# A change to a kernel

A Trainium2 kernel in raw Bass. Each change is traced through the code before it is run; then its result is given, and at the end why.

## The inputs

The reference program's inputs, by name, type and shape:

~~~text
L0_attn_x: float32 [2, 1024, 512]
L0_attn_log_decay: float32 [16]
L0_attn_Wq: float32 [512, 512]
L0_attn_Wk: float32 [512, 512]
L0_attn_Wv: float32 [512, 512]
L0_attn_Wo: float32 [512, 512]
L0_attn_Wg1: float32 [512, 32]
L0_attn_Wg2: float32 [32, 512]
L0_attn_norm_w: float32 [512]
L0_ffn_W1: float32 [2048, 512]
L0_ffn_W2: float32 [512, 2048]
L0_ffn_W3: float32 [2048, 512]
L1_attn_z: float32 [4, 512, 512]
L1_attn_W_bc: float32 [128, 512]
L1_attn_W_dt: float32 [512, 64]
L1_attn_b_dt: float32 [512]
L1_attn_A_log: float32 [512, 32]
L1_attn_D_param: float32 [512]
L1_ffn_w_gate_up: float32 [4096, 512]
L1_ffn_w_down: float32 [512, 2048]
~~~

## The kernel

This version passes the check below. Parts that the changes do not touch are left out, as marked.

~~~python
from contextlib import ExitStack
import concourse.bass as bass
from concourse import mybir
F32 = mybir.dt.float32
F32R = mybir.dt.float32r
BF16 = mybir.dt.bfloat16
ALU = mybir.AluOpType
ACT = mybir.ActivationFunctionType
P = 128
D = 512
KD = D // P
BATCH, SEQ = 2, 1024
TOK = BATCH * SEQ
TT = 512
NT = TOK // TT
TILES_PER_SEQ = SEQ // TT
HID = 2048
NH, HD = 16, 32
HPT = P // HD
CH = 128
CPT = TT // CH
NS = 32
RK = 64
# ... lines 24 to 27 left out
C_ID, C_MEAN, C_HEAD, C_HAD, C_DIFF, C_MASK, C_POS, C_BD = (i * P for i in range(8))
C_REV = 8 * P
C_M1, C_M2, C_EPS = C_REV + 1, C_REV + 2, C_REV + 3
# ... lines 31 to 33 left out
class Prog:
    def __init__(self, nc, ctx):
        self.nc, self.ctx = nc, ctx
    def sb(self, name, shape, dt=F32):
        return self.ctx.enter_context(self.nc.sbuf_tensor(name, shape, dt))
    def ps(self, name, shape, dt=F32):
        return self.ctx.enter_context(self.nc.psum_tensor(name, shape, dt))
    def sem(self, name):
        return self.nc.alloc_semaphore(name)
# ... lines 43 to 46 left out
def hadamard_phase(nc, const, w2n, aw_hi, aw_lo, w2h, cn, aw, x_dram, x, s_x):
    NC = HID // P
    STAGES = NC.bit_length() - 1
# ... lines 50 to 62 left out
        last = bufs[STAGES % 2]
# ... lines 64 to 66 left out
            def _(sp):
                sp.dma_start(a[:, :, :], w2n).then_inc(s_w2, 16)
                sp.dma_start(const[:, :], cn).then_inc(s_const, 16)
                for t in range(NT):
                    sp.dma_start(x[:, :, t * TT:(t + 1) * TT], x_dram[:, :, t * TT:(t + 1) * TT]).then_inc(s_x[t], 16)
                for i in range(4):
                    sp.wait_ge(s_lo, i)
                    sp.dma_start(aw_raw[:, 0], aw[i]).then_inc(s_aw, 16)
                for c in range(0, NC, 4):
                    sp.wait_ge(s_ev, c + 4)
                    sp.dma_start(w2h[:, c:c + 4, :], other[:, c:c + 4, :]).then_inc(s_out, 16)
                sp.wait_ge(s_out, 16 * (NC // 4))
            @block.vector
            def _(dve):
                dve.wait_ge(s_w2, 16)
                for s in range(STAGES):
                    h = 1 << s
                    src = bufs[s % 2][:, :, :].rearrange("p (g two h) d -> p g two (h d)", two=2, h=h)
                    dst = bufs[(s + 1) % 2][:, :, :].rearrange("p (g two h) d -> p g two (h d)", two=2, h=h)
                    if s:
                        dve.wait_ge(s_stage, 2 * s)
                    dve.tensor_tensor(dst[:, :, 0], src[:, :, 0], src[:, :, 1], ALU.add).then_inc(s_stage, 1)
                    dve.tensor_tensor(dst[:, :, 1], src[:, :, 0], src[:, :, 1], ALU.subtract).then_inc(s_stage, 1)
            @block.tensor
            def _(pe):
                pe.wait_ge(s_stage, 2 * STAGES)
                pe.wait_ge(s_const, 16)
                for c in range(NC):
                    if c >= 4:
                        pe.wait_ge(s_ev, c - 3)
                    pe.matmul(acc[:, c % 4], const[:, C_HAD:C_HAD + P], last[:, c, :]).then_inc(s_mm, 1)
            @block.scalar
            def _(act):
                for i in range(4):
                    act.wait_ge(s_aw, 16 * (i + 1))
                    act.copy(aw_hi[:, i], aw_raw[:, 0]).then_inc(s_hi, 1)
                for c in range(NC):
                    act.wait_ge(s_mm, c + 1)
                    act.mul(other[:, c, :], acc[:, c % 4], float(HID) ** -0.5).then_inc(s_ev, 1)
            @block.gpsimd
            def _(pool):
                for i in range(4):
                    pool.wait_ge(s_hi, i + 1)
                    pool.tensor_tensor(aw_lo[:, i], aw_raw[:, 0], aw_hi[:, i].bitcast(F32), ALU.subtract)\
                        .then_inc(s_lo, 1)
def attention_phase(nc, const, x, s_x, aw_hi, aw_lo, ld_tok, ld_feat, ld_cols, wg1_d, wg2_d, nw_d):
    with ExitStack() as ctx:
# ... lines 114 to 133 left out
        st = p.sb("state", [P, KD, CH])
# ... lines 135 to 144 left out
        s_dexp, s_dm = p.sem("decay_exp"), p.sem("decay_masked")
        s_xh, s_xl = p.sem("attn_xh"), p.sem("attn_xl")
        s_pj = p.sem("proj_done")
        s_at, s_dt = p.sem("proj_taken_by_act"), p.sem("proj_taken_by_dve")
# ... lines 149 to 161 left out
        TPS = TILES_PER_SEQ
# ... lines 163 to 166 left out
        with nc.Block() as block:
            @block.sync
            def _(sp):
                sp.dma_start(ldt, ld_tok).then_inc(s_sm, 16)
                sp.dma_start(ldf, ld_feat).then_inc(s_sm, 16)
                sp.dma_start(nw, nw_d).then_inc(s_sm, 16)
                sp.dma_start(kdec[:, :], ld_cols).then_inc(s_sm, 16)
                sp.dma_start(wg1[:, :, :], wg1_d).then_inc(s_sm, 16)
                sp.dma_start(wg2[:, :], wg2_d).then_inc(s_sm, 16)
            @block.tensor
            def _(pe):
                pe.wait_ge(s_sm, 96)
                def tile(b, u):
# ... lines 180 to 186 left out
                    def project(name, w, m):
                        out = bank(at[name] + m)
                        for k in range(KD):
                            mm = three_passes(pe, out, aw_hi[:, w, k, m * P:(m + 1) * P],
                                              aw_lo[:, w, k, m * P:(m + 1) * P],
                                              xh[:, k, :], xl[:, k, :], k == 0, k == KD - 1)
                        mm.then_inc(s_pj, 1)
# ... lines 194 to 198 left out
                    for c in range(CPT):
                        out = bank(at["v"] + c)
                        cs = slice(c * CH, (c + 1) * CH)
                        for k in range(KD):
                            mm = three_passes(pe, out, xh[:, k, cs], xl[:, k, cs],
# ... lines 204 to 206 left out
                    for k in range(KD):
                        mm = pe.matmul(g1_ps, wg1[:, k, :], x[:, k, bass.ts(t, TT)],
# ... lines 209 to 215 left out
                    for c in range(CPT):
                        out = bank(at["kT"] + c)
                        for m in range(KD):
                            mm = pe.transpose(out[:, m * P:(m + 1) * P], kT[:, m, c * CH:(c + 1) * CH],
                                              const[:, C_ID:C_ID + P])
                        mm.then_inc(s_pj, 1)
                    for c in range(CPT):
                        n = CPT * t + c
                        cs = slice(c * CH, (c + 1) * CH)
                        for j in range(HPT):
                            r = slice(j * HD, (j + 1) * HD)
                            pe.wait_ge(s_pr, HPT * n)
                            for m in range(KD):
                                mm = pe.matmul(scores[:, j, m, :], kT[r, m, cs], qT[r, m, cs])
# ... lines 230 to 238 left out
                        for m in range(KD):
                            mm = pe.matmul(u_ps[:, m, :], kd[:, c, m * P:(m + 1) * P], v[:, c, m * P:(m + 1) * P])
                        mm.then_inc(s_u, 1)
                        for j in range(HPT):
                            pe.wait_ge(s_pr, HPT * n + j + 1)
                            for m in range(KD):
                                h = m * HPT + j
                                mm = pe.matmul(o_ps[j * HD:(j + 1) * HD, m, :], v[:, c, h * HD:(h + 1) * HD],
# ... lines 247 to 260 left out
            def _(act):
                act.wait_ge(s_sm, 96)
                for j in range(HPT):
                    for m in range(KD):
                        h = m * HPT + j
                        act.activation(dmask[:, j, m, :], const[:, C_DIFF:C_DIFF + P], ACT.Exp,
                                       scale=ldt[:, h:h + 1]).then_inc(s_dexp, 1)
                for m in range(KD):
                    act.activation(qdec[:, m, :], const[:, C_POS:C_POS + P], ACT.Exp,
                                   scale=ldf[:, m:m + 1]).then_inc(s_dexp, 1)
                act.activation(kdec[:, :], kdec[:, :], ACT.Exp,
                               scale=const[:, C_REV:C_REV + 1]).then_inc(s_dexp, 1)
# ... lines 273 to 275 left out
                with act.Fori(0, NT) as t:
# ... lines 277 to 291 left out
                    for m in range(KD):
# ... lines 293 to 295 left out
                        act.activation(sd[:, m % 2], proj[:, (at["norm"] + m) % 2], ACT.Sqrt,
                                       bias=const[:, C_EPS:C_EPS + 1]).then_inc(s_at, 1)
# ... lines 298 to 300 left out
            def _(dve):
# ... lines 302 to 358 left out
                with dve.Fori(0, BATCH) as b:
                    dve.wait_ge(s_st, (SEQ // CH + 1) * b)
                    dve.memset(st[:, :, :], 0.0).then_inc(s_st, 1)
                    with dve.Fori(0, TPS) as u:
                        tile(b, u)
def layernorm_phase(nc, const, tag, x, xh=None, xl=None, out=None):
    with ExitStack() as ctx:
# ... lines 366 to 371 left out
        s_m, s_c, s_q, s_v, s_s, s_r, s_x, s_h, s_l, s_o = (p.sem(f"{tag}_{n}") for n in (
            "mean", "centred", "squares", "var", "sd", "rstd", "x", "hi", "lo", "stored"))
        with nc.Block() as block:
            def tiles(eng, stages):
                with eng.Fori(0, NT // 2) as i:
                    for stage in stages:
                        for s in range(2):
                            stage(2 * i + s, s, 2 * i)
            @block.tensor
            def _(pe):
                def means(t, s, done):
                    pe.wait_ge(s_c, done)
                    for k in range(KD):
                        mm = pe.matmul(mean[:, s], const[:, C_MEAN:C_MEAN + P], x[:, k, bass.ts(t, TT)],
                                       start=(k == 0), stop=(k == KD - 1))
                    mm.then_inc(s_m, 1)
                def variances(t, s, done):
                    pe.wait_ge(s_q, t + 1)
                    pe.wait_ge(s_s, done)
                    for k in range(KD):
                        mm = pe.matmul(var[:, s], const[:, C_MEAN:C_MEAN + P], sq[:, s, k, :],
                                       start=(k == 0), stop=(k == KD - 1))
                    mm.then_inc(s_v, 1)
                tiles(pe, [means, variances])
            @block.vector
            def _(dve):
                def centre(t, s, done):
                    dve.wait_ge(s_m, t + 1)
                    dve.wait_ge(s_x, done)
                    dve.wait_ge(s_q, done)
                    dve.tensor_tensor(xc[:, s], x[:, :, bass.ts(t, TT)],
                                      mean[:, s].unsqueeze(1).to_broadcast([P, KD, TT]),
                                      ALU.subtract).then_inc(s_c, 1)
                def scale(t, s, done):
                    dve.wait_ge(s_s, t + 1)
                    dve.reciprocal(sd[:, s], sd[:, s]).then_inc(s_r, 1)
                    dve.wait_ge(s_r, t + 1)
                    dve.tensor_tensor(x[:, :, bass.ts(t, TT)], xc[:, s],
                                      sd[:, s].unsqueeze(1).to_broadcast([P, KD, TT]), ALU.mult).then_inc(s_x, 1)
                tiles(dve, [centre, scale])
            @block.scalar
            def _(act):
                def square(t, s, done):
                    act.wait_ge(s_c, t + 1)
                    act.wait_ge(s_v, done)
                    act.activation(sq[:, s], xc[:, s], ACT.Square).then_inc(s_q, 1)
                def root(t, s, done):
                    act.wait_ge(s_v, t + 1)
                    act.wait_ge(s_x, done)
                    act.activation(sd[:, s], var[:, s], ACT.Sqrt, bias=const[:, C_EPS:C_EPS + 1]).then_inc(s_s, 1)
                def high(t, s, done):
                    act.wait_ge(s_x, t + 1)
                    act.copy(xh[:, :, bass.ts(t, TT)], x[:, :, bass.ts(t, TT)]).then_inc(s_h, 1)
                tiles(act, [square, root] + ([high] if xh is not None else []))
            if xh is not None:
                @block.gpsimd
                def _(pool):
                    with pool.Fori(0, NT) as t:
                        pool.wait_ge(s_h, t + 1)
                        pool.tensor_tensor(xl[:, :, bass.ts(t, TT)], x[:, :, bass.ts(t, TT)],
                                           xh[:, :, bass.ts(t, TT)].bitcast(F32), ALU.subtract).then_inc(s_l, 1)
            if out is not None:
                @block.sync
                def _(sp):
                    with sp.Fori(0, NT) as t:
                        sp.wait_ge(s_x, t + 1)
                        sp.dma_start(out[:, :, bass.ts(t, TT)], x[:, :, bass.ts(t, TT)]).then_inc(s_o, 16)
                    sp.wait_ge(s_o, 16 * NT)
def ffn_phase(nc, tag, x, xh, xl, w13_d, w2_d):
    with ExitStack() as ctx:
# ... lines 442 to 455 left out
        s_raw, s_wh, s_wl = (p.sem(f"{tag}_{n}") for n in ("w_in", "w_hi", "w_lo"))
        s_gu, s_s, s_h, s_hh, s_hl, s_y, s_add = (p.sem(f"{tag}_{n}") for n in (
            "gate_up_done", "silu_done", "h_done", "h_hi", "h_lo", "y_done", "y_added"))
        NQ = NT * HC
        with nc.Block() as block:
            @block.sync
            def _(sp):
                with sp.Fori(0, NG) as g:
                    sp.wait_ge(s_wl, 2 * g)
                    sp.dma_start(raw13[:, :, :, :].rearrange("p a k n -> p (a k n)"), w13_d[:, g, :]).then_inc(s_raw, 16)
                    sp.dma_start(raw2[:, :, :].rearrange("p c d -> p (c d)"), w2_d[:, g, :]).then_inc(s_raw, 16)
            @block.gpsimd
            def _(pool):
                with pool.Fori(0, NG // 2) as gp:
                    for slot in range(2):
                        g = gp * 2 + slot
                        pool.wait_ge(s_wh, 2 * g + 2)
                        pool.tensor_tensor(w13l[:, slot], raw13[:, :, :, :], w13h[:, slot].bitcast(F32),
                                           ALU.subtract).then_inc(s_wl, 1)
                        pool.tensor_tensor(w2l[:, slot], raw2[:, :, :], w2h[:, slot].bitcast(F32),
                                           ALU.subtract).then_inc(s_wl, 1)
            @block.tensor
            def _(pe):
                def gate_up(g, t, c, slot):
                    q = (g * NT + t) * HC + c
                    pe.wait_ge(s_h, q + 1)
                    for a, out in ((0, gate), (1, up)):
                        for k in range(KD):
                            cs = slice(c * P, (c + 1) * P)
                            mm = three_passes(pe, out[:, c], w13h[:, slot, a, k, cs], w13l[:, slot, a, k, cs],
                                              xh[:, k, bass.ts(t, TT)], xl[:, k, bass.ts(t, TT)],
                                              k == 0, k == KD - 1)
                    mm.then_inc(s_gu, 1)
                def down(g, t, c, slot):
                    q = (g * NT + t) * HC + c
                    pe.wait_ge(s_hl, q + 1)
                    if c == 0:
                        pe.wait_ge(s_add, g * NT + t)
                    for m in range(KD):
                        ms = slice(m * P, (m + 1) * P)
                        mm = three_passes(pe, y[:, m], w2h[:, slot, c, ms], w2l[:, slot, c, ms],
                                          hh[:, c], hl[:, c], c == 0, c == HC - 1)
                    mm.then_inc(s_y, 1)
                def tile(g, t, slot, before):
                    gate_up(g, t, 0, slot)
                    if before is not None:
                        down(*before)
                    gate_up(g, t, 1, slot)
                    down(g, t, 0, slot)
# ... lines 505 to 517 left out
            def _(act):
                def split(g, slot):
                    act.wait_ge(s_raw, 32 * g + 32)
                    act.wait_ge(s_y, HC + NQ * (g - 1) if not isinstance(g, int) or g else 0)
                    act.copy(w13h[:, slot], raw13[:, :, :, :]).then_inc(s_wh, 1)
                    act.copy(w2h[:, slot], raw2[:, :, :]).then_inc(s_wh, 1)
                def tile(g, t):
                    for c in range(HC):
                        q = (g * NT + t) * HC + c
                        act.wait_ge(s_gu, q + 1)
                        act.wait_ge(s_h, q + 1)
                        act.activation(sg[:, c], gate[:, c], ACT.Silu).then_inc(s_s, 1)
                        act.wait_ge(s_h, q + HC + 1)
                        act.wait_ge(s_y, q + 1)
                        act.copy(hh[:, c], h[:, c]).then_inc(s_hh, 1)
# ... lines 533 to 540 left out
                split(0, 0)
                with act.Fori(0, NG // 2 - 1) as gp:
                    groups(gp, False)
                groups(NG // 2 - 1, True)
            @block.vector
            def _(dve):
                dve.sem_inc(s_h, HC)
                dve.sem_inc(s_y, HC)
                def hidden(g, t, c):
                    q = (g * NT + t) * HC + c
                    dve.wait_ge(s_s, q + 1)
                    dve.tensor_tensor(h[:, c], sg[:, c], up[:, c], ALU.mult).then_inc(s_h, 1)
                    dve.wait_ge(s_h, q + HC + 1)
                    dve.wait_ge(s_hh, q + 1)
                    dve.wait_ge(s_y, q + 1)
                    dve.tensor_tensor(hl[:, c], h[:, c], hh[:, c].bitcast(F32), ALU.subtract).then_inc(s_hl, 1)
                def add(g, t):
                    dve.wait_ge(s_y, HC + (g * NT + t + 1) * HC)
                    dve.tensor_tensor(x[:, :, bass.ts(t, TT)], x[:, :, bass.ts(t, TT)], y[:, :, :],
                                      ALU.add).then_inc(s_add, 1)
                def tile(g, t, before):
                    hidden(g, t, 0)
                    if before is not None:
                        dve.wait_ge(s_add, before[0] * NT + before[1])
                        add(*before)
                    hidden(g, t, 1)
                def groups(gp, first):
                    for slot in range(2):
                        g = gp * 2 + slot
                        tile(g, 0, None if first and slot == 0 else (g - 1, NT - 1))
                        with dve.Fori(1, NT) as t:
                            tile(g, t, (g, t - 1))
                groups(0, True)
# ... lines 574 to 790 stand in the diff
    s_x = [nc.alloc_semaphore(f"x_in{t}") for t in range(NT)]
    with ExitStack() as ctx:
        p = Prog(nc, ctx)
        const = p.sb("const", [P, CW])
        x = p.sb("x", [P, KD, TOK])
        with ExitStack() as attn:
            q = Prog(nc, attn)
            aw_hi = q.sb("attn_w_hi_sb", [P, 4, KD, D], F32R)
            aw_lo = q.sb("attn_w_lo_sb", [P, 4, KD, D], F32R)
            hadamard_phase(nc, const, w2n, aw_hi, aw_lo, w2h, cn, aw, x_d, x, s_x)
            attention_phase(nc, const, x, s_x, aw_hi, aw_lo, ld_tok, ld_feat, ld_cols, wg1_d, wg2_d, nw_d)
        with ExitStack() as parts:
            q = Prog(nc, parts)
            xh, xl = q.sb("x_hi0", [P, KD, TOK], F32R), q.sb("x_lo0", [P, KD, TOK], F32R)
# ... lines 805 to 811 stand in the diff
            layernorm_phase(nc, const, "ln2", x, xh, xl)
            ffn_phase(nc, "ffn1", x, xh, xl, w13b, w2b)
        layernorm_phase(nc, const, "ln3", x, out=out)
def kernel(**inputs):
    import ml_dtypes
    import numpy as np
    import concourse.bacc as bacc
    from concourse.bass_utils import run_bass_kernel_spmd
    def rows(w):
        return np.ascontiguousarray(w.reshape(w.shape[0] // P, P, w.shape[1]).transpose(1, 0, 2))
    def grouped(w1t, w3t):
        both = np.stack([rows(w1t), rows(w3t)], axis=1).reshape(P, 2, KD, NG, GW)
        return np.ascontiguousarray(both.transpose(0, 3, 1, 2, 4)).reshape(P, NG, 2 * KD * GW)
    n = {k: np.asarray(v) for k, v in inputs.items()}
    f = np.float32
    i = np.arange(P)
    const = np.zeros((P, CW), f)
    const[:, C_ID:C_ID + P] = np.eye(P)
    const[:, C_MEAN:C_MEAN + P] = 1.0 / D
    const[:, C_HEAD:C_HEAD + P] = (i[:, None] // HD == i[None] // HD) / HD
    had = np.ones((1, 1))
    while len(had) < P:
        had = np.block([[had, had], [had, -had]])
    const[:, C_HAD:C_HAD + P] = had
    const[:, C_DIFF:C_DIFF + P] = np.maximum(i[None] - i[:, None], 0)
# ... lines 837 to 840 left out
    const[:, C_M1] = -(i >= NS).astype(f)
    const[:, C_M2] = -(i >= 2 * NS).astype(f)
    const[:, C_EPS] = EPS
    sel = np.zeros((3 * NS, NS, P), ml_dtypes.bfloat16)
    for s in range(NS):
        sel[s::NS, s] = 1
    ld = n["L0_attn_log_decay"]
    wbc = n["L1_attn_W_bc"].T
    wb, wc = wbc[:, RK:RK + NS], wbc[:, RK + NS:]
    arrays = {
        "x_t": rows(n["L0_attn_x"].reshape(TOK, D).T),
        "const": const,
        "w2a_t": rows(n["L0_ffn_W2"].T),
        "attn_w": np.stack([rows(n[f"L0_attn_{w}"]) for w in ("Wq", "Wk", "Wv", "Wo")]),
        "ld_tok": np.ascontiguousarray(np.broadcast_to(ld, (P, NH))),
        "ld_feat": np.ascontiguousarray(np.repeat(ld, HD).reshape(KD, P).T),
        "ld_cols": np.ascontiguousarray(np.broadcast_to(np.repeat(ld, HD), (P, D))),
        "wg1": rows(n["L0_attn_Wg1"]),
        "wg2": np.ascontiguousarray(n["L0_attn_Wg2"]),
# ... lines 860 to 866 stand in the diff
        "w13b": grouped(n["L1_ffn_w_gate_up"][:HID].T, n["L1_ffn_w_gate_up"][HID:].T),
        "w2b": rows(n["L1_ffn_w_down"].T).reshape(P, NG, HC * D),
    }
    nc = bacc.Bacc("TRN2", target_bir_lowering=False, num_devices=1)
    args = [nc.dram_tensor(f"in_{k}", a.shape, mybir.dt.from_np(a.dtype), kind="ExternalInput").ap()
            for k, a in arrays.items()]
    out = nc.dram_tensor("out_t", (P, KD, TOK), F32, kind="ExternalOutput").ap()
    program(nc, *args, out)
    r = run_bass_kernel_spmd(nc, [{f"in_{k}": a for k, a in arrays.items()}], core_ids=[0])
    got = r.results[0]["out_t"]
    return np.ascontiguousarray(got.transpose(2, 1, 0)).reshape(BATCH, SEQ, D)
~~~

## The check

Each version is built for the chip and then run in the instruction-level simulator with its race detector on. The run must end, and the outputs must be finite and agree with the reference within bounds. A version can fail by a data race, a semaphore race, a deadlock, NaN or inf, wrong values, a read of memory that it has not written, or a refusal by the build. The simulator fills memory that was never written with NaN and refuses most reads of bytes that still belong to an earlier tile.

## Change 1, to the kernel above

~~~diff
--- before.py
+++ after.py
@@ -574,217 +574,286 @@
                 with dve.Fori(1, NG // 2) as gp:
                     groups(gp, False)
                 add(NG - 1, NT - 1)
-def scan_phase(nc, const, x, sel_d, wbc_d, wdt_d, fp_d):
-    HALVES, HF = 2, KD // 2
+def scan_prepare_phase(nc, const, x, sel, feat, a, delta, du, parts, sel_d, wbc_d, wdt_d, fp_d):
     with ExitStack() as ctx:
         p = Prog(nc, ctx)
-        sel = p.sb("selectors", [3 * NS, NS, P], BF16)
-        wbc = p.sb("w_bc", [P, KD, RK + 6 * NS])
+        bdt = feat[:, 0:KD]
+        wbc = p.sb("w_bc", [P, KD, 2, P])
         wdt = p.sb("w_dt", [RK, D])
-        feat = p.sb("scan_feat", [P, 2 * KD])
-        bdt, dpar = feat[:, 0:KD], feat[:, KD:2 * KD]
-        a = p.sb("a_neg", [P, KD, NS])
-        rank = p.sb("rank", [RK, TT])
-        soft = p.sb("soft", [P, KD, TT])
-        delta = p.sb("delta", [P, KD, TT])
-        du = p.sb("du", [P, KD, TT])
-        bc_hi = p.sb("bc_hi", [3 * NS, 2, TT], BF16)
-        bc_r = p.sb("bc_rest", [3 * NS, 2, TT])
-        parts = p.sb("bc_parts", [3 * NS, 2, TT], BF16)
-        bs = p.sb("b_spread", [P, 2, TT])
-        db = p.sb("d_b", [P, 2, HF, TT])
-        hs = p.sb("h_states", [P, 2, HF, TT])
-        hc = p.sb("h_times_c", [P, 2, HF, TT])
-        hlast = p.sb("h_last", [P, KD, NS])
-        tmp = p.sb("y_tmp", [P, TT])
-        b_ps = p.ps("b_ps", [P, 2, TT])
-        c_ps = p.ps("c_ps", [P, 2, TT])
-        da = p.ps("decay", [P, HF, TT])
-        y = p.ps("scan_y", [P, HF, TT])
-        names = ("in", "a", "rank_mm", "rank", "bc_mm", "split", "dt_mm", "abs", "relu", "soft", "delta", "du",
-                 "b_mm", "c_mm", "b_spread", "decay", "db", "h", "hlast", "hc", "ysum", "ytmp", "yout", "zero")
-        (s_in, s_a, s_rm, s_r, s_bm, s_sp, s_dm, s_ab, s_re, s_so, s_de, s_du, s_b, s_c, s_bs, s_da, s_db,
-         s_h, s_hl, s_hc, s_y, s_yt, s_yo, s_z) = (p.sem(f"scan_{n}") for n in names)
-        STEPS = HALVES * NS
-        TPS = TILES_PER_SEQ
-        SPLIT = 5
-        def steps(eng, t, body, after_half=None):
-            for half in range(HALVES):
-                for n in range(2):
-                    body(STEPS * t + NS * half + n, n, half, n, n == 0)
-                with eng.Fori(1, NS // 2) as i:
-                    for u in range(2):
-                        body(STEPS * t + NS * half + 2 * i + u, u, half, 2 * i + u, False)
-                if after_half:
-                    after_half(half)
+        rank = p.sb("rank", [RK, 2, TT])
+        soft = p.sb("soft", [P, 2, KD, TT])
+        bc_hi = p.sb("bc_hi", [3 * NS, 2, 2, TT], BF16)
+        bc_r = p.sb("bc_rest", [3 * NS, 2, 2, TT])
+        bc = p.ps("bc_rank", [P, 2, 2, TT])
+        dt = p.ps("dt", [P, KD, TT])
+        s_in, s_a, s_bc, s_r, s_dt, s_ab, s_re, s_so, s_de, s_du, s_sp, s_pt = (p.sem(f"prep_{n}") for n in (
+            "in", "a", "bc_mm", "rank", "dt_mm", "abs", "relu", "soft", "delta", "du", "split", "parts"))
+        RH = RK // 2
+        def tiles(eng, stages):
+            with eng.Fori(0, NT // 2) as i:
+                for stage in stages:
+                    for s in range(2):
+                        stage(2 * i + s, s, 2 * i)
         with nc.Block() as block:
             @block.sync
             def _(sp):
-                sp.dma_start(sel[:, :, :], sel_d).then_inc(s_in, 16)
-                sp.dma_start(wbc[:, :, :], wbc_d).then_inc(s_in, 16)
+                sp.dma_start(wbc[:, :, :, :], wbc_d).then_inc(s_in, 16)
                 sp.dma_start(wdt[:, :], wdt_d).then_inc(s_in, 16)
                 sp.dma_start(feat[:, :], fp_d[:, 0:2 * KD]).then_inc(s_in, 16)
                 sp.dma_start(a[:, :, :], fp_d[:, 2 * KD:].rearrange("p (k n) -> p k n", k=KD)).then_inc(s_in, 16)
+                sp.dma_start(sel[:, :, :], sel_d).then_inc(s_in, 16)
+                sp.wait_ge(s_in, 80)
             @block.tensor
             def _(pe):
                 pe.wait_ge(s_in, 80)
-                with pe.Fori(0, NT) as t:
-                    pe.wait_ge(s_yo, HF * HALVES * t)
-                    for k in range(KD):
-                        mm = pe.matmul(y[0:RK, 0], wbc[:, k, 0:RK], x[:, k, bass.ts(t, TT)],
-                                       start=(k == 0), stop=(k == KD - 1))
-                    mm.then_inc(s_rm, 1)
-                    pe.wait_ge(s_h, HF * STEPS * t + HF)
+                def project(t, s, done):
+                    pe.wait_ge(s_r, 2 * done)
+                    pe.wait_ge(s_sp, 2 * done)
                     for i in range(2):
                         for k in range(KD):
-                            cs = slice(RK + 3 * NS * i, RK + 3 * NS * (i + 1))
-                            mm = pe.matmul(da[0:3 * NS, i], wbc[:, k, cs], x[:, k, bass.ts(t, TT)],
+                            mm = pe.matmul(bc[:, s, i], wbc[:, k, i, :], x[:, k, bass.ts(t, TT)],
                                            start=(k == 0), stop=(k == KD - 1))
-                        mm.then_inc(s_bm, 1)
-                    pe.wait_ge(s_r, t + 1)
-                    for m in range(KD):
-                        if m < 2:
-                            pe.wait_ge(s_r, t + 1)
-                        else:
-                            pe.wait_ge(s_re, KD * t + m - 1)
-                        pe.matmul(y[:, m % 2], wdt[:, m * P:(m + 1) * P], rank[:, :]).then_inc(s_dm, 1)
-                    def sum_states(s, slot, start):
-                        pe.wait_ge(s_hc, s + 3)
-                        for f in range(HF):
-                            mm = pe.matmul(y[:, f], const[:, C_ID:C_ID + P], hc[:, slot, f, :],
-                                           start=start, stop=True, skip_group_check=True)
-                        mm.then_inc(s_y, 1)
-                    def body(s, slot, half, n, first):
-                        pe.wait_ge(s_bs, s + 1)
-                        if first:
-                            pe.wait_ge(s_sp, SPLIT * t + SPLIT)
-                        pe.matmul(b_ps[:, slot], sel[:, n, :], parts[:, 0, :]).then_inc(s_b, 1)
-                        pe.wait_ge(s_hc, s + 1)
-                        pe.matmul(c_ps[:, slot], sel[:, n, :], parts[:, 1, :]).then_inc(s_c, 1)
-                        if first:
-                            return
-                        if isinstance(n, int) and n == 1:
-                            if half == 0:
-                                pe.wait_ge(s_re, KD * t + KD)
-                            pe.wait_ge(s_yo, HF * (HALVES * t + half))
-                        sum_states(s - 1, 1 - slot, isinstance(n, int) and n == 1)
-                    def tail(half):
-                        sum_states(STEPS * t + NS * (half + 1) - 1, 1, False)
-                    steps(pe, t, body, tail)
+                        mm.then_inc(s_bc, 1)
+                def step_size(t, s, done):
+                    pe.wait_ge(s_r, 2 * t + 2)
+                    for m in range(KD):
+                        pe.wait_ge(s_re, KD * t + m + 1 if s else KD * t + m)
+                        pe.matmul(dt[:, m], wdt[:, m * P:(m + 1) * P], rank[:, s]).then_inc(s_dt, 1)
+                tiles(pe, [project, step_size])
             @block.scalar
             def _(act):
                 act.wait_ge(s_in, 80)
                 act.activation(a[:, :, :], a[:, :, :], ACT.Exp).then_inc(s_a, 1)
                 act.wait_ge(s_a, 1)
                 act.mul(a[:, :, :], a[:, :, :], -1.0).then_inc(s_a, 1)
+                def ranks(t, s, done):
+                    act.wait_ge(s_bc, 2 * t + 2)
+                    act.wait_ge(s_dt, KD * done)
+                    for i in range(2):
+                        act.copy(rank[i * RH:(i + 1) * RH, s], bc[P - RH:P, s, i]).then_inc(s_r, 1)
+                def magnitude(t, s, done):
+                    act.wait_ge(s_de, done)
+                    for m in range(KD):
+                        act.wait_ge(s_dt, KD * t + m + 1)
+                        act.activation(soft[:, s, m, :], dt[:, m], ACT.Abs, bias=bdt[:, m:m + 1]).then_inc(s_ab, 1)
+                def exponent(t, s, done):
+                    act.wait_ge(s_ab, KD * t + KD)
+                    act.activation(soft[:, s], soft[:, s], ACT.Exp, scale=-1.0).then_inc(s_so, 1)
+                def logarithm(t, s, done):
+                    act.wait_ge(s_so, 2 * done + s + 1)
+                    act.activation(soft[:, s], soft[:, s], ACT.Ln, bias=1.0).then_inc(s_so, 1)
+                tiles(act, [ranks, magnitude, exponent, logarithm])
                 act.wait_ge(s_a, 2)
-                with act.Fori(0, NT) as t:
-                    act.wait_ge(s_rm, t + 1)
-                    act.copy(rank[:, :], y[0:RK, 0]).then_inc(s_r, 1)
-                    act.wait_ge(s_de, t)
-                    for m in range(KD):
-                        act.wait_ge(s_dm, KD * t + m + 1)
-                        act.activation(soft[:, m, :], y[:, m % 2], ACT.Abs, bias=bdt[:, m:m + 1]).then_inc(s_ab, 1)
-                    act.wait_ge(s_ab, KD * t + KD)
-                    act.activation(soft[:, :, :], soft[:, :, :], ACT.Exp, scale=-1.0).then_inc(s_so, 1)
-                    act.wait_ge(s_so, 2 * t + 1)
-                    act.activation(soft[:, :, :], soft[:, :, :], ACT.Ln, bias=1.0).then_inc(s_so, 1)
-                    act.wait_ge(s_du, t + 1)
-                    act.wait_ge(s_sp, SPLIT * t + SPLIT)
-                    def body(s, slot, half, n, first):
-                        act.wait_ge(s_b, s + 1)
-                        act.wait_ge(s_db, s + 1)
-                        act.copy(bs[:, slot], b_ps[:, slot]).then_inc(s_bs, 1)
-                        for f in range(HF):
-                            act.wait_ge(s_h, HF * s + f + 1)
-                            act.activation(da[:, f], delta[:, HF * half + f, :], ACT.Exp,
-                                           scale=a[:, HF * half + f, bass.ds(n, 1)]).then_inc(s_da, 1)
-                        act.wait_ge(s_h, HF * s + 2 * HF)
-                        act.copy(hlast[:, HF * half:HF * (half + 1), bass.ds(n, 1)],
-                                 hs[:, slot, :, TT - 1:TT]).then_inc(s_hl, 1)
-                    steps(act, t, body)
+            @block.vector
+            def _(dve):
+                dve.memset(parts[:, :, NT * TT:], 0.0).then_inc(s_pt, 1)
+                def first(t, s, done):
+                    dve.wait_ge(s_r, 2 * t + 2)
+                    dve.wait_ge(s_pt, done + 1)
+                    dve.tensor_copy(bc_hi[:, s], bc[0:3 * NS, s]).then_inc(s_sp, 1)
+                def first_rest(t, s, done):
+                    dve.wait_ge(s_sp, 2 * done + s + 1)
+                    dve.scalar_tensor_tensor(out=bc_r[:, s], in0=bc_hi[:, s], scalar=const[0:3 * NS, C_M1:C_M1 + 1],
+                                             in1=bc[0:3 * NS, s], op0=ALU.mult, op1=ALU.add).then_inc(s_sp, 1)
+                def second(t, s, done):
+                    dve.wait_ge(s_sp, 2 * done + s + 3)
+                    dve.tensor_copy(bc_hi[:, s], bc_r[:, s]).then_inc(s_mid, 1)
+                def second_rest(t, s, done):
+                    dve.wait_ge(s_mid, t + 1)
+                    dve.scalar_tensor_tensor(out=bc_r[:, s], in0=bc_hi[:, s], scalar=const[0:3 * NS, C_M2:C_M2 + 1],
+                                             in1=bc_r[:, s], op0=ALU.mult, op1=ALU.add).then_inc(s_rest, 1)
+                def third(t, s, done):
+                    dve.wait_ge(s_rest, t + 1)
+                    dve.tensor_copy(parts[:, :, bass.ts(t, TT)], bc_r[:, s]).then_inc(s_pt, 1)
+                def positive(t, s, done):
+                    for m in range(KD):
+                        dve.wait_ge(s_ab, KD * t + m + 1)
+                        dve.tensor_scalar(delta[:, m, bass.ts(t, TT)], dt[:, m], bdt[:, m:m + 1], 0.0,
+                                          ALU.add, ALU.max).then_inc(s_re, 1)
+                def softplus(t, s, done):
+                    dve.wait_ge(s_re, KD * t + KD)
+                    dve.wait_ge(s_so, 2 * done + s + 3)
+                    dve.tensor_tensor(delta[:, :, bass.ts(t, TT)], delta[:, :, bass.ts(t, TT)], soft[:, s],
+                                      ALU.add).then_inc(s_de, 1)
+                s_mid, s_rest = p.sem("prep_mid"), p.sem("prep_rest")
+                tiles(dve, [first, first_rest, second, second_rest, positive, third, softplus])
             @block.gpsimd
             def _(pool):
-                pool.sem_inc(s_bs, 2)
-                pool.sem_inc(s_db, 2)
                 with pool.Fori(0, NT) as t:
-                    pool.wait_ge(s_du, t + 1)
-                    def body(s, slot, half, n, first):
-                        pool.wait_ge(s_bs, s + 3)
-                        pool.wait_ge(s_hl, s + 1)
-                        pool.tensor_tensor(db[:, slot], du[:, HF * half:HF * (half + 1), :],
-                                           bs[:, slot].unsqueeze(1).to_broadcast([P, HF, TT]),
-                                           ALU.mult).then_inc(s_db, 1)
-                    steps(pool, t, body)
+                    pool.wait_ge(s_de, t + 1)
+                    pool.tensor_tensor(du[:, :, bass.ts(t, TT)], delta[:, :, bass.ts(t, TT)],
+                                       x[:, :, bass.ts(t, TT)], ALU.mult).then_inc(s_du, 1)
+def scan_phase(nc, const, x, sel, feat, a, delta, du, parts):
+    HF = KD // 2
+    SEGS = TILES_PER_SEQ * 2
+    Q = 4
+    with ExitStack() as ctx:
+        p = Prog(nc, ctx)
+        dpar = feat[:, KD:2 * KD]
+        bs = p.sb("b_spread", [P, Q, TT])
+        db = p.sb("d_b", [P, Q, HF, TT])
+        hs = p.sb("h_states", [P, 2, HF, TT])
+        hc = p.sb("h_times_c", [P, 2, HF, TT])
+        hlast = p.sb("h_last", [P, KD, NS])
+        tmp = p.sb("y_tmp", [P, HF, TT])
+        b_ps = p.ps("b_ps", [P, 2, TT])
+        c_ps = p.ps("c_ps", [P, 2, TT])
+        da = p.ps("decay", [P, HF, TT])
+        y = p.ps("scan_y", [P, HF, TT])
+        names = ("b_mm", "c_mm", "b_spread", "decay", "db", "h", "hlast", "hc", "ysum", "ytmp", "yout", "zero",
+                 "go_act", "go_pool")
+        s_b, s_c, s_bs, s_da, s_db, s_h, s_hl, s_hc, s_y, s_yt, s_yo, s_z, s_ga, s_gp = (p.sem(f"scan_{n}") for n in names)
+        C_BS, C_DB, C_H, C_HL, C_HC = 2, Q, Q * HF, 2, 2
+        class Step:
+            def __init__(self, b, seg, n, known):
+                self.b, self.seg, self.n, self.known = b, seg, n, known
+                self.s = SEGS * NS * b + NS * seg + n
+                self.half = seg % 2
+                self.t = TILES_PER_SEQ * b + seg // 2
+            def after(self, k):
+                if self.known and self.n + k >= NS:
+                    return Step(self.b, self.seg + 1, self.n + k - NS, True)
+                return Step(self.b, self.seg, self.n + k, self.known)
+        def steps(eng, b, seg, body):
+            def some(i, known):
+                for u in range(Q):
+                    body(Step(b, seg, Q * i + u, known), u)
+            some(0, True)
+            with eng.Fori(1, NS // Q - 1) as i:
+                some(i, False)
+            some(NS // Q - 1, True)
+        with nc.Block() as block:
+            @block.tensor
+            def _(pe):
+                def spread_b(st, u):
+                    pe.wait_ge(s_bs, st.s - 2 + 1 + C_BS)
+                    pe.matmul(b_ps[:, u % 2], sel[:, st.n, :], parts[:, 0, bass.ts(st.t, TT)]).then_inc(s_b, 1)
+                def spread_c(st, u):
+                    pe.wait_ge(s_hc, st.s - 2 + 1 + C_HC)
+                    pe.matmul(c_ps[:, u % 2], sel[:, st.n, :], parts[:, 1, bass.ts(st.t, TT)]).then_inc(s_c, 1)
+                def sum_states(s, u, start):
+                    pe.wait_ge(s_hc, s + 1 + C_HC)
+                    for f in range(HF):
+                        mm = pe.matmul(y[:, f], const[:, C_ID:C_ID + P], hc[:, u % 2, f, :],
+                                       start=start, stop=True, skip_group_check=True)
+                    mm.then_inc(s_y, 1)
+                def body(st, u):
+                    if not (st.known and st.n == 0):
+                        start = st.known and st.n == 1
+                        if start:
+                            pe.wait_ge(s_yo, HF * (SEGS * st.b + st.seg))
+                        sum_states(st.s - 1, u - 1, start)
+                    spread_c(st.after(1), u + 1)
+                    spread_b(st.after(Q), u)
+                zero = Step(0, 0, 0, True)
+                spread_c(zero, 0)
+                for k in range(Q):
+                    spread_b(zero.after(k), k)
+                with pe.Fori(0, BATCH) as b:
+                    for seg in range(SEGS):
+                        steps(pe, b, seg, body)
+                        sum_states(SEGS * NS * b + NS * (seg + 1) - 1, 1, False)
+            @block.scalar
+            def _(act):
+                def take_b(st, u):
+                    act.wait_ge(s_b, st.s + 1)
+                    act.wait_ge(s_db, st.s - Q + 1 + C_DB)
+                    act.copy(bs[:, u % Q], b_ps[:, u % 2]).then_inc(s_bs, 1)
+                def decays(st, f):
+                    m = HF * st.half + f
+                    act.wait_ge(s_h, HF * (st.s - 1) + f + 1 + C_H)
+                    if st.known:
+                        act.sem_inc(s_ga, 1)
+                    act.activation(da[:, f], delta[:, m, bass.ts(st.t, TT)], ACT.Exp,
+                                   scale=a[:, m, bass.ds(st.n, 1)]).then_inc(s_da, 1)
+                def keep(s, u, half, n):
+                    act.wait_ge(s_h, HF * s + HF + C_H)
+                    act.copy(hlast[:, HF * half:HF * (half + 1), bass.ds(n, 1)],
+                             hs[:, u % 2, :, TT - 1:TT]).then_inc(s_hl, 1)
+                def body(st, u):
+                    decays(st, 0)
+                    take_b(st.after(2), u + 2)
+                    decays(st, 1)
+                    if not (st.known and st.n == 0):
+                        keep(st.s - 1, u - 1, st.half, st.n - 1)
+                zero = Step(0, 0, 0, True)
+                for k in range(2):
+                    take_b(zero.after(k), k)
+                with act.Fori(0, BATCH) as b:
+                    for seg in range(SEGS):
+                        steps(act, b, seg, body)
+                        keep(SEGS * NS * b + NS * (seg + 1) - 1, 1, seg % 2, NS - 1)
+            @block.gpsimd
+            def _(pool):
+                pool.sem_inc(s_bs, C_BS)
+                pool.sem_inc(s_db, C_DB)
+                def body(st, u):
+                    pool.wait_ge(s_bs, st.s + 1 + C_BS)
+                    pool.wait_ge(s_h, HF * (st.s - Q + 1) + C_H)
+                    if st.known:
+                        pool.sem_inc(s_gp, 1)
+                    pool.tensor_tensor(db[:, u], du[:, HF * st.half:HF * (st.half + 1), bass.ts(st.t, TT)],
+                                       bs[:, u].unsqueeze(1).to_broadcast([P, HF, TT]),
+                                       ALU.mult).then_inc(s_db, 1)
+                with pool.Fori(0, BATCH) as b:
+                    for seg in range(SEGS):
+                        steps(pool, b, seg, body)
             @block.vector
             def _(dve):
-                dve.sem_inc(s_hl, 2)
-                dve.sem_inc(s_hc, 2)
-                dve.sem_inc(s_h, HF)
-                def tile(b, u):
-                    t = b * TPS + u
-                    dve.wait_ge(s_bm, 2 * t + 2)
-                    dve.wait_ge(s_y, STEPS * t)
-                    src = da[0:3 * NS, :, :]
-                    dve.tensor_copy(bc_hi[:, :, :], src).then_inc(s_sp, 1)
-                    dve.wait_ge(s_sp, SPLIT * t + 1)
-                    dve.scalar_tensor_tensor(out=bc_r[:, :, :], in0=bc_hi[:, :, :], scalar=const[0:3 * NS, C_M1:C_M1 + 1],
-                                             in1=src, op0=ALU.mult, op1=ALU.add).then_inc(s_sp, 1)
-                    dve.wait_ge(s_sp, SPLIT * t + 2)
-                    dve.tensor_copy(bc_hi[:, :, :], bc_r[:, :, :]).then_inc(s_sp, 1)
-                    dve.wait_ge(s_sp, SPLIT * t + 3)
-                    dve.scalar_tensor_tensor(out=bc_r[:, :, :], in0=bc_hi[:, :, :], scalar=const[0:3 * NS, C_M2:C_M2 + 1],
-                                             in1=bc_r[:, :, :], op0=ALU.mult, op1=ALU.add).then_inc(s_sp, 1)
-                    dve.wait_ge(s_sp, SPLIT * t + 4)
-                    dve.tensor_copy(parts[:, :, :], bc_r[:, :, :]).then_inc(s_sp, 1)
-                    dve.wait_ge(s_da, HF * STEPS * t)
-                    for m in range(KD):
-                        dve.wait_ge(s_ab, KD * t + m + 1)
-                        dve.tensor_scalar(delta[:, m, :], y[:, m % 2], bdt[:, m:m + 1], 0.0, ALU.add, ALU.max)\
-                           .then_inc(s_re, 1)
-                    dve.wait_ge(s_re, KD * t + KD)
-                    dve.wait_ge(s_so, 2 * t + 2)
-                    dve.tensor_tensor(delta[:, :, :], delta[:, :, :], soft[:, :, :], ALU.add).then_inc(s_de, 1)
-                    dve.wait_ge(s_de, t + 1)
-                    dve.wait_ge(s_db, STEPS * t)
-                    dve.tensor_tensor(du[:, :, :], delta[:, :, :], x[:, :, bass.ts(t, TT)], ALU.mult).then_inc(s_du, 1)
+                dve.sem_inc(s_hl, C_HL)
+                dve.sem_inc(s_hc, C_HC)
+                dve.sem_inc(s_h, C_H)
+                def scan(st, u, f):
+                    m = HF * st.half + f
+                    dve.wait_ge(s_da, HF * st.s + f + 1)
+                    dve.tensor_tensor_scan(hs[:, u % 2, f, :], da[:, f], db[:, u, f, :],
+                                           hlast[:, m, bass.ds(st.n, 1)], ALU.mult, ALU.add).then_inc(s_h, 1)
+                def times_c(s, u):
+                    dve.wait_ge(s_h, HF * s + HF + C_H)
+                    dve.wait_ge(s_c, s + 1)
+                    dve.tensor_tensor(hc[:, u % 2], hs[:, u % 2],
+                                      c_ps[:, u % 2].unsqueeze(1).to_broadcast([P, HF, TT]),
+                                      ALU.mult).then_inc(s_hc, 1)
+                def leave(b, seg):
+                    done = SEGS * b + seg
+                    dve.wait_ge(s_y, NS * (done + 1))
+                    for f in range(HF):
+                        m = HF * (seg % 2) + f
+                        xt = x[:, m, bass.ts(TILES_PER_SEQ * b + seg // 2, TT)]
+                        dve.wait_ge(s_yo, HF * done)
+                        dve.scalar_tensor_tensor(out=tmp[:, f], in0=xt, scalar=dpar[:, m:m + 1], in1=y[:, f],
+                                                 op0=ALU.mult, op1=ALU.add).then_inc(s_yt, 1)
+                    for f in range(HF):
+                        m = HF * (seg % 2) + f
+                        xt = x[:, m, bass.ts(TILES_PER_SEQ * b + seg // 2, TT)]
+                        dve.wait_ge(s_yt, HF * done + f + 1)
+                        dve.tensor_tensor(xt, xt, tmp[:, f], ALU.add).then_inc(s_yo, 1)
+                def body(st, u):
+                    dve.wait_ge(s_db, st.s + 1 + C_DB)
+                    dve.wait_ge(s_hl, st.s - 1 + C_HL)
+                    dve.wait_ge(s_hc, st.s - 1 + C_HC)
+                    scan(st, u, 0)
+                    if not (st.known and st.n == 0):
+                        if not (st.known and st.n == 1 and st.seg == 0):
+                            dve.wait_ge(s_y, st.s - 2)
+                        else:
+                            dve.wait_ge(s_y, SEGS * NS * st.b)
+                        times_c(st.s - 1, u - 1)
+                    scan(st, u, 1)
+                    if st.known and st.n == 1 and st.seg > 0:
+                        leave(st.b, st.seg - 1)
+                with dve.Fori(0, BATCH) as b:
+                    dve.wait_ge(s_hl, SEGS * NS * b + C_HL)
+                    dve.memset(hlast[:, :, :], 0.0).then_inc(s_z, 1)
                     dve.wait_ge(s_z, b + 1)
-                    dve.wait_ge(s_hl, STEPS * t + 2)
-                    def body(s, slot, half, n, first):
-                        dve.wait_ge(s_db, s + 3)
-                        dve.wait_ge(s_hl, s + 1)
-                        dve.wait_ge(s_hc, s + 1)
-                        for f in range(HF):
-                            m = HF * half + f
-                            dve.wait_ge(s_da, HF * s + f + 1)
-                            dve.tensor_tensor_scan(hs[:, slot, f, :], da[:, f], db[:, slot, f, :],
-                                                   hlast[:, m, bass.ds(n, 1)], ALU.mult, ALU.add).then_inc(s_h, 1)
-                        dve.wait_ge(s_h, HF * s + 2 * HF)
-                        dve.wait_ge(s_c, s + 1)
-                        if first:
-                            dve.wait_ge(s_y, s)
-                        else:
-                            dve.wait_ge(s_y, s - 1)
-                        dve.tensor_tensor(hc[:, slot], hs[:, slot],
-                                          c_ps[:, slot].unsqueeze(1).to_broadcast([P, HF, TT]),
-                                          ALU.mult).then_inc(s_hc, 1)
-                    def leave(half):
-                        dve.wait_ge(s_y, STEPS * t + NS * (half + 1))
-                        for f in range(HF):
-                            m = HF * half + f
-                            i = (HALVES * t + half) * HF + f
-                            xt = x[:, m, bass.ts(t, TT)]
-                            dve.wait_ge(s_yo, i)
-                            dve.scalar_tensor_tensor(out=tmp[:, :], in0=xt, scalar=dpar[:, m:m + 1], in1=y[:, f],
-                                                     op0=ALU.mult, op1=ALU.add).then_inc(s_yt, 1)
-                            dve.wait_ge(s_yt, i + 1)
-                            dve.tensor_tensor(xt, xt, tmp[:, :], ALU.add).then_inc(s_yo, 1)
-                    steps(dve, t, body, leave)
-                with dve.Fori(0, BATCH) as b:
-                    dve.wait_ge(s_hl, STEPS * TPS * b + 2)
-                    dve.memset(hlast[:, :, :], 0.0).then_inc(s_z, 1)
-                    with dve.Fori(0, TPS) as u:
-                        tile(b, u)
+                    for seg in range(SEGS):
+                        if seg >= 2:
+                            dve.wait_ge(s_hl, SEGS * NS * b + NS * (seg - 1) + C_HL)
+                        steps(dve, b, seg, body)
+                        last = SEGS * NS * b + NS * (seg + 1) - 1
+                        dve.wait_ge(s_y, last - 1)
+                        times_c(last, 1)
+                    leave(b, SEGS - 1)
 def program(nc, x_d, cn, w2n, aw, ld_tok, ld_feat, ld_cols, wg1_d, wg2_d, nw_d, w13a, sel_d, wbc_d, wdt_d,
             fp_d, w13b, w2b, out):
     w2h = nc.dram_tensor("w2_hadamard", (P, HID // P, D), F32, kind="Internal").ap()
@@ -805,7 +874,15 @@
             layernorm_phase(nc, const, "ln0", x, xh, xl)
             ffn_phase(nc, "ffn0", x, xh, xl, w13a, w2h.rearrange("p (g c) d -> p g (c d)", g=NG))
         layernorm_phase(nc, const, "ln1", x)
-        scan_phase(nc, const, x, sel_d, wbc_d, wdt_d, fp_d)
+        with ExitStack() as scan:
+            q = Prog(nc, scan)
+            sel = q.sb("selectors", [3 * NS, NS, P], BF16)
+            feat = q.sb("scan_feat", [P, 2 * KD])
+            a = q.sb("a_neg", [P, KD, NS])
+            delta, du = q.sb("delta", [P, KD, TOK]), q.sb("delta_x", [P, KD, TOK])
+            bc_parts = q.sb("bc_parts", [3 * NS, 2, TOK + TT], BF16)
+            scan_prepare_phase(nc, const, x, sel, feat, a, delta, du, bc_parts, sel_d, wbc_d, wdt_d, fp_d)
+            scan_phase(nc, const, x, sel, feat, a, delta, du, bc_parts)
         with ExitStack() as parts:
             q = Prog(nc, parts)
             xh, xl = q.sb("x_hi1", [P, KD, TOK], F32R), q.sb("x_lo1", [P, KD, TOK], F32R)
@@ -860,7 +937,8 @@
         "norm_w": np.ascontiguousarray(n["L0_attn_norm_w"].reshape(KD, P).T),
         "w13a": grouped(n["L0_ffn_W1"].T, n["L0_ffn_W3"].T),
         "selectors": sel,
-        "wbc": rows(np.concatenate([wbc[:, :RK], wb, wb, wb, wc, wc, wc], axis=1)),
+        "wbc": rows(np.concatenate([wb, wb, wb, wbc[:, :RK // 2], wc, wc, wc, wbc[:, RK // 2:RK]], axis=1))
+        .reshape(P, KD, 2, P),
         "wdt": np.ascontiguousarray(n["L1_attn_W_dt"].T),
         "scan_feat": np.concatenate([n["L1_attn_b_dt"].reshape(KD, P).T, n["L1_attn_D_param"].reshape(KD, P).T,
                                      rows(n["L1_attn_A_log"]).reshape(P, KD * NS)], axis=1),
~~~

### Trace

1. The hunks, in order.
 - Hunk 1 replaces `scan_phase` by `scan_prepare_phase` and a new `scan_phase`.
   - Prepare: `wbc` becomes `[P, KD, 2, P]`; `rank`, `soft`, `bc_hi`, `bc_r` get two slots; PSUM is `bc` (4 banks) and `dt` (4 banks). Semaphores are `s_in, s_a, s_bc, s_r, s_dt, s_ab, s_re, s_so, s_de, s_du, s_sp, s_pt, s_mid, s_rest`. A `tiles` helper runs each stage for two tiles per trip.
   - Scan: `bs` and `db` have Q = 4 slots, `hs` and `hc` two; PSUM is `b_ps, c_ps, da, y`, two banks each. There are 14 semaphores, a `Step` class, and segments inside a loop over `b`.
 - Hunk 2 (`program`): `sel, feat, a, delta, du, bc_parts` are allocated outside both phases.
 - Hunk 3 (`kernel`): the columns of `wbc` are reordered into two blocks of 128.

2. Layout of hunk 3. Each block is 3·32 + 32 = 128 columns: `wb, wb, wb, first half of rank`, then `wc, wc, wc, second half`. Hence `bc[0:96, s, i]` holds three copies of B or C, and `bc[96:128, s, i]` holds half a rank. `rank[i * RH:(i + 1) * RH, s]` receives 32 partitions starting at 0 or 32. The shape `(P, KD, 2, P)` matches the tile, and this closes.

3. Space. Large per-partition residents in prepare: `x` 32 KiB, `delta` 32, `du` 32, `soft` 16, `bc_parts` 10, `sel` 8, `bc_r` 8, and `wbc`, `rank`, `bc_hi`, `const` about 4 each, with `wdt` 2. That is near 156 KiB of roughly 208. PSUM is 4 + 4 = 8 banks in prepare and 2 + 2 + 2 + 2 = 8 in scan. Both fit.

4. Prepare inputs. Five DMAs each add 16 to `s_in`; PE and ACT wait for 80. `sel` and `feat` are covered too. `bdt` reaches DVE through `s_ab`, which follows ACT's wait. The memset of `parts[:, :, NT * TT:]` touches only the padding tile. Closed.

5. Projection and bank reuse, by hand. On trip i = 0, `project(0,0,0)` and `project(1,1,0)` wait for 0 and fill banks 0–1 and 2–3, leaving `s_bc` = 4. `ranks(0)` waits for 2, `ranks(1)` for 4; `s_r` ends at 4. `first(t)` waits `s_r` ≥ 2t+2, so ACT has left that slot before DVE reads it. On trip i = 1, `done` = 2, and PE waits `s_r` ≥ 4 and `s_sp` ≥ 4. One pair of tiles gives `s_sp` two from `first` and two from `first_rest`, the last readers of `bc`. The reuse is ordered.

6. The split chain on DVE. For i = 0, `first` makes `s_sp` 1, 2; `first_rest` waits for 1, 2 and makes 3, 4; `second` waits for 3, 4 and writes `bc_hi` after its reader; `second_rest` waits `s_mid` ≥ t+1; `third` waits `s_rest` ≥ t+1. On the next trip `first` waits `s_pt` ≥ 3, that is the memset plus two `third`s. Every same-engine dependency has a wait, as the Trainium skill's warning on DRAIN asks.

7. The step size, tile 0. The PE line is `pe.wait_ge(s_re, KD * t + m + 1 if s else KD * t + m)`. Python groups it as `(KD*t+m+1) if s else (KD*t+m)`. With t = 0, s = 0 the waits are 0, 1, 2, 3. Matmul m = 0 runs, `s_dt` = 1. `magnitude(0)` waits `s_dt` ≥ 1, raises `s_ab` to 1; `positive(0)` waits for 1 and raises `s_re` to 1. Matmul m = 1 then runs. After m = 3, `s_dt` = 4, `s_ab` = 4, `s_re` = 4. Tile 0 completes.

8. The step size, tile 1, where t = 1 and s = 1. Matmul m = 0 waits `s_re` ≥ 4·1 + 0 + 1 = 5. Can anything raise `s_re` past 4 before this matmul?
 - `s_re` is incremented only in `positive`: `dve.tensor_scalar(delta[:, m, ...], dt[:, m], ...).then_inc(s_re, 1)`. No `sem_inc(s_re, ...)` appears in this phase, unlike the scan phase's offsets.
 - The fifth increment is `positive(1, m=0)`, behind `dve.wait_ge(s_ab, KD * t + m + 1)` = 5.
 - The fifth increment of `s_ab` is `magnitude(1, m=0)`, behind `act.wait_ge(s_dt, KD * t + m + 1)` = 5.
 - The fifth increment of `s_dt` comes from `pe.matmul(dt[:, m], ...).then_inc(s_dt, 1)` for t = 1, m = 0: the instruction behind the wait for 5.
 The circle closes: PE waits on DVE, DVE on ACT, ACT on PE.

9. Could another order free it? Stage order on PE is `project, project, step_size(0), step_size(1)`. ACT sits in `magnitude(1)` with `exponent` behind it, and DVE in `positive(1)` with `third` behind it. The pool queue waits `s_de` ≥ 1 and sits idle. No other stage touches `s_re`. For bank m to be free, the release by tile 0 would be the count 4·0 + m + 1, at most 4; the number asked for is one that only the present tile's own result supplies. The s = 0 form on tile 2 (8 + m) would ask only for all of tile 1 plus this tile's earlier banks, so it is not the trouble. The cycle stands on every schedule.

10. Is something else met earlier in the run? Hadamard, attention, `ln0`, `ffn0` and `ln1` are untouched. Before the stall in prepare, PE writes `dt[:, m+1]` while DVE and ACT are finished with bank m, because tile 0's waits serialize them, and `bc` slots are ordered by step 5. `a` is exponentiated and negated with waits on `s_a`. No race appears before the stall.

11. The scan phase, briefly. `after(Q)` at the end of the last segment reaches t = 4, which is the zeroed padding of `parts`. `take_b` waits with `C_DB` = Q, matching four slots of `bs`; pool waits on `s_h` of step s − 4 for `db`. `decays` reuses `da[:, f]` after the scan of step s − 1. The `s_ga` and `s_gp` increments have no waiter. None of these lines is reached.

12. Weighing. Layout, space, DMA arrival and the split chain all hold. The one certain fault is the wait for `s_re` ≥ 5 ahead of the matmul that alone leads to the fifth increment. It is met in the first trip of the prepare loops, independent of timing, so the forecast is that the run stops there with PE, ACT and DVE waiting on each other.

Verdict before the run: it deadlocks (chance of passing: 3 in 100).

### Result

The version deadlocked.

~~~text
DeadlockException: Deadlock detected!
simulate(): machine quiescent with 10 timeline(s) still parked — deadlock:
  Core 0: PE waits for DVE, DVE waits for ACT, ACT waits for PE.
  The program has branches, so an instruction said to be still to come may never run.
  Core 0: PE is stuck at I-3269 (Matmult, kernel.py:621): prep_relu (Sem174) is 4 and must be >= 5. DVE I-3423 (TensorScalarPtr, kernel.py:671) adds 1 on each pass of its loop, and DVE is stuck in that loop at I-10223; 7 more instructions would add to it.
  Core 0: DVE is stuck at I-10223 (FusedRegOps, just before kernel.py:671): prep_abs (Sem173) is 4 and must be >= 5. ACT I-3321 (Activation, kernel.py:638) adds 1 on each pass of its loop, and ACT is stuck in that loop at I-3340; 7 more instructions would add to it.
  Core 0: ACT is stuck at I-3340 (Activation, kernel.py:638): prep_dt_mm (Sem172) is 4 and must be >= 5. PE I-3246 (Matmult, kernel.py:621) adds 1 on each pass of its loop, and PE is stuck in that loop at I-3269; 7 more instructions would add to it.
  Core 0: SP is stuck at I-3551 (EventSemaphore, just after kernel.py:604): barrier_Pool_Activation_PE_DVE_SP_release (Sem97) is 0 and must be >= 1. PL I-3554 (EventSemaphore) would add 4, but comes 7 instructions after I-10230, where PL is stuck; 4 more instructions would add to it.
  Core 0: PL is stuck at I-10230 (FusedRegOps, just before kernel.py:684): prep_delta (Sem176) is 0 an
~~~

## Trying a fix

Step 8 found this: the message's PE wait for `prep_relu` (4, needs 5), DVE wait for `prep_abs` and ACT wait for `prep_dt_mm` are its circle. A repair must make the odd tile wait for bank `m`'s release by tile `t - 1`, count `KD * (t - 1) + m + 1`.

~~~diff
--- before.py
+++ after.py
@@ -618,5 +618,5 @@
                     pe.wait_ge(s_r, 2 * t + 2)
                     for m in range(KD):
-                        pe.wait_ge(s_re, KD * t + m + 1 if s else KD * t + m)
+                        pe.wait_ge(s_re, KD * (t - 1) + m + 1 if s else KD * t + m)
                         pe.matmul(dt[:, m], wdt[:, m * P:(m + 1) * P], rank[:, s]).then_inc(s_dt, 1)
                 tiles(pe, [project, step_size])
~~~

Tile 1 now waits for 1 to 4, which tile 0 supplies; each count follows ACT's and DVE's reads of that bank. Odd tiles never give a negative count, and tile 2's 8 to 11 stay reachable. Space is unchanged. The remaining risk is the scan phase, which has not run yet; its slot counts, offsets and segment boundaries agree when recounted, so a pass is likely. Chance of passing: 88 in 100.

The patched version passed the check.

The run confirms that the ring is gone and that the scan phase, reached here for the first time, passes the check; the patched version was not run on a chip. The patch cures the fault and gives up no part of the change. The try says that a repair must use the count `KD * (t - 1) + m + 1`, which is too strict: `KD * t + m` would also break the ring on odd tiles, since it covers that release and needs nothing from the matmul that waits. That even form, left as it was, is safe but orders more than bank reuse needs: on tile 2 it asks for 8 to 11, where 5 to 8 would free the banks.

## Why change 1 failed

The rule comes from the code: a wait that frees a bank must cover the bank's previous use, and its count must be reachable without the instruction behind the wait.

Before the change the banks were shared as `y[:, m % 2]`, and for `m` of 2 or more PE waited with `pe.wait_ge(s_re, KD * t + m - 1)`. That is the release of the same bank two matmuls earlier, a count that never needed the matmul behind the wait.

A chip would hang too: the Trainium skill's hang page lists unsatisfiable semaphore waits as a cause.

The trace in hindsight. Step 8 decided it, and it holds. Step 9's sentence that no other stage touches `s_re` is not exact: `softplus` waits on it with `dve.wait_ge(s_re, KD * t + KD)`, but it does not raise it, so the ring stands. Step 9's picture of the pool queue waiting for `s_de` ≥ 1 is confirmed, since `prep_delta` is 0. The failing run said nothing about the scan phase in step 11, which it did not reach; the patched version ran it and passed. The deciding steps rested on no left-out lines.

To carry over. When a wait frees a buffer, such as a PSUM bank shared by a pair of unrolled tiles, put numbers into each of its forms for the first trip. Check that the count covers the buffer's previous use and can be reached without the result of the instruction that waits.
